# A change to a kernel

A Trainium2 kernel in Tile. Each change is traced through the code before it is run; then its result is given, and at the end why.

## The inputs

From the reference program:

~~~python
kernel_name = 'mk_cond_seq_d1_seqx_r2_a43de0'
~~~

The reference program's inputs, by name, type and shape:

~~~text
x: float32 [16, 512, 512]
cond_1024: float32 [16, 512]
mask_BxSxSx11_ik0: int32 [16, 512, 512, 11]
L0_cond_W_self: float32 [512, 1024]
L0_cond_b_self: float32 [512]
L0_cond_w_bias: float32 [11]
L0_cond_b_bias: float32 []
L0_cond_Wq: float32 [2, 512, 512]
L0_cond_bq: float32 [2, 512]
L0_cond_Wk: float32 [2, 512, 512]
L0_cond_bk: float32 [2, 512]
L0_cond_Wout: float32 [2, 16, 32, 512]
L0_cond_bout: float32 [2, 512]
~~~

## The kernel

This version passes the check below. Parts that the changes do not touch are left out, as marked.

~~~python
from contextlib import ExitStack
import concourse.bass as bass
import concourse.tile as tile
from concourse import mybir
from concourse._compat import with_exitstack
F32 = mybir.dt.float32
I32 = mybir.dt.int32
AF = mybir.ActivationFunctionType
ALU = mybir.AluOpType
AX = mybir.AxisListType
P = 128
NEG = -9000000000000000.0
@with_exitstack
def gat_kernel(
    ctx: ExitStack,
    tc: tile.TileContext,
    xT,
    xn,
    xkvT,
    qT,
    adj,
    wsT,
# ... lines 23 to 33 left out
):
    nc = tc.nc
    B, F, N = xT.shape
    NG, L = adj.shape[3], adj.shape[4]
    H, DH = 16, 32
    C = F // P
    HL = P // DH
    NT = N // P
    BM = B * NG
    S = 2 * NG
    W = H * S
    ND = NG - 1
    WD = H * 2 * ND
    R = P // HL
    HN = (N - NG) // 2
    SCALE = float(1.0 / DH**0.5)
    PSUM = bass.MemoryType.PSUM
    DRAM = bass.MemoryType.DRAM
    const = ctx.enter_context(tc.tile_pool(name="const", bufs=1))
    dram = ctx.enter_context(tc.tile_pool(name="dram", bufs=1, space=DRAM))
    late = ctx.enter_context(tc.tile_pool(name="late", bufs=1))
    load = ctx.enter_context(tc.tile_pool(name="load", bufs=2))
    sfp = ctx.enter_context(tc.tile_pool(name="sfp", bufs=3))
    msk = ctx.enter_context(tc.tile_pool(name="msk", bufs=2))
    ps_s = ctx.enter_context(tc.tile_pool(name="ps_s", bufs=2, space=PSUM))
    acc = {}
    def bank(name):
        return acc["pool"].tile([P, 512], F32, tag="acc", name=name)
    ctx.enter_context(tc.manual_schedule())
    ws_v = const.tile([P, C, F], F32, name="ws_v")
    ws_s = const.tile([P, 4, 2, F // 2], F32, name="ws_s")
    qw = const.tile([P, C, B], F32, name="qw")
    qwD = const.tile([P, 2, B], F32, name="qwD")
    wb_sb = const.tile([P, L], F32, name="wb_sb")
    bb_sb = const.tile([P, 1], F32, name="bb_sb")
    kvn = const.tile([P, C, BM], F32, name="kvn")
    g0 = const.tile([P, C, WD], F32, tag="g", name="g0")
    zero = const.tile([P, HL * 2 * DH], F32, name="zero")
    cq_d = dram.tile([B, H, 2, NG], F32, name="cq_d")
    EARLY = 5
    parts_of = ((0, EARLY), (EARLY, B))
    vw_d = [dram.tile([2, C, (hi - lo) * NG, P], F32, name=f"vw_d{lo}") for lo, hi in parts_of]
    bd_d = [dram.tile([C, hi - lo, 32, HL, 2, DH], F32, name=f"bd_d{lo}") for lo, hi in parts_of]
    g_d = dram.tile([C * C, P, B - 2, WD // C], F32, name="g_d")
    g1_d = dram.tile([C * C, P, WD // C], F32, name="g1_d")
    nz_d = dram.tile([B, N], F32, name="nz_d")
    xs, xns, rss, adjs, nzs, sfs, cqs, gs, vds = {}, {}, {}, {}, {}, {}, {}, {}, {}
    adds, fulls, wts, outs, held, conds, prods = {}, {}, {}, [], [None] * 3, {}, {}
    sums, parts, done, cleared = {}, {}, {}, []
    ksums, fsums, terms, weighs, smalls, cqD, nzD, outsum, outt, whole = [{} for _ in range(10)]
    def behind(one, other):
        if other is not None:
            info = mybir.DependencyInfo(mybir.DependencyClass.Sync, mybir.DependencyReason.DATA)
            tc.add_manual_dep(one.ins, other.ins.name, info, reason="loads in turn")
    def load_x(b, ks=range(C), ins=None):
        if ks[0] == 0:
            if b % 4 == 3:
                t = late.tile([P, B, HL, 2, ND], F32, tag="st", name=f"x{b}").rearrange("p b h d m -> p (b h d m)")
                xs[b] = t[:, : C * N].rearrange("p (c n) -> p c n", c=C)
            else:
                xs[b] = load.tile([P, C, N], F32, tag=f"x{b % 4}", name=f"x{b}", bufs=1)
        at = slice(ks[0], ks[-1] + 1)
        behind(nc.sync.dma_start(xs[b][:, at], xT[b].rearrange("(c p) n -> p c n", p=P)[:, at]), ins)
    def load_xn(b, h, ins=None, js=slice(0, 2)):
        if js.start == 0:
            xns[b, h] = load.tile([P, 2, F], F32, tag="xn", name=f"xn{b}_{h}")
        rows = xn[b].rearrange("(p h j) f -> p h j f", h=2, j=2)[:, h]
        behind(nc.sync.dma_start(xns[b, h][:, js], rows[:, js]), ins)
    def load_adj(b, h, ins=None, ts=slice(0, 2)):
        if ts.start == 0:
            adjs[b, h] = load.tile([P, 2, S * L], I32, tag="adj", name=f"adj{b}_{h}", bufs=3)
        a = adj[b, h * 2 * P : (h + 1) * 2 * P].rearrange("(t p) d m l -> p t (d m l)", p=P)
        behind(nc.sync.dma_start(adjs[b, h][:, ts], a[:, ts]), ins)
    def load_cq(b, ins=None):
        cqs[b] = load.tile([P, 2, HL, S], F32, tag="cq", name=f"cq{b}")
        for p in range(2):
            behind(nc.sync.dma_start(
                cqs[b][bass.ts(p, P // 2)].rearrange("p c h m -> p (c h m)"),
                cq_d[b : b + 1, bass.ts(p, H // 2)].rearrange("b h d m -> b (h d m)").partition_broadcast(P // 2),
            ), ins if p == 0 else None)
    def load_keys(b, ks=range(C), ins=None):
        if ks[0] == 0:
            gs[b] = (gp if b % 2 else const).tile([P, C, WD], F32, tag="g", name=f"g{b}", bufs=1)
        src = g1_d if b == 1 else g_d[:, :, b - 2]
        at = slice(C * ks[0], C * (ks[-1] + 1))
        to = gs[b].rearrange("p c (a w) -> p (c a) w", a=C)[:, at]
        behind(nc.sync.dma_start(to, src.rearrange("x p w -> p x w")[:, at]), ins)
    def load_values(b, ins=None, home=None):
        pool, tag = home or (gp, "vd")
        vds[b] = pool.tile([P, 2, HL, 2, DH], F32, tag=tag, name=f"vd{b}", bufs=1)
        for a in range(HL):
            of = bd_d[b >= EARLY][a // 2 * 2 : a // 2 * 2 + 2, b if b < EARLY else b - EARLY]
            behind(nc.sync.dma_start(
                vds[b][bass.ts(a, R)].rearrange("p c e i g -> p c (e i g)"), of.rearrange("c r e i g -> r c (e i g)")
            ), ins if a == 0 else None)
    def clear_first():
        n = C * EARLY * 32 // P
        nc.gpsimd.dma_start(
            bd_d[0].rearrange("c b r e i g -> (c b r) (e i g)").rearrange("(n p) w -> p n w", p=P),
            zero.unsqueeze(1).to_broadcast([P, n, HL * 2 * DH]),
        )
    def clear_rest(n, ins):
        rows = (B - EARLY) * 8
        to = bd_d[1][n // 2].rearrange("b r e i g -> (b r) (e i g)").rearrange("(n p) w -> p n w", p=rows)
        behind(nc.sync.dma_start(
            to[:, n % 2 * 2 : n % 2 * 2 + 2], zero[:rows].unsqueeze(1).to_broadcast([rows, 2, HL * 2 * DH])
        ), ins)
    def blocks(n):
# ... lines 142 to 144 left out
        for e in range(HL):
            for i in range(2):
                j = (e * S) // 32 + i
                for d in range(2):
                    lo = max(e * S + d * NG, 32 * j)
                    hi = min(e * S + (d + 1) * NG, 32 * j + 32)
                    if lo < hi:
                        m, r = lo - e * S - d * NG, lo - 32 * j
                        found.append((bb[:, r : r + hi - lo, e, i], vv[d, :, m : m + hi - lo, e]))
        return found
    def clears(b):
        at = cleared.count(b)
        cleared.append(b)
        if b < 3 and (b, at) != (0, 0):
            clear_rest(3 * b - 1 + at, done["exp" if at == 1 else "xsum"])
    def spill(n, queue=nc.sync):
        for _ in range(n):
            queue.dma_start(*copies.pop(0))
    def row_sum(b, j):
        if j == 0:
            rss[b] = msk.tile([P, 4], F32, tag="rs", name=f"rs{b}")
        t = xns[b, j // 2]
        nc.scalar.activation(t[:, j % 2], t[:, j % 2], AF.Identity, accum_out=rss[b][:, j : j + 1])
    def row_flag(b):
        t = rss[b, "flag"] = msk.tile([P, 4], F32, tag="nz4", name=f"nz4_{b}")
        nc.gpsimd.tensor_scalar(t, rss[b], 0.0, 0.0, ALU.is_equal, ALU.is_equal)
    def store_nz(b):
        nc.sync.dma_start(nz_d[b].rearrange("(p j) -> p j", j=4), rss.pop((b, "flag")))
    def load_nz(b, ins=None):
        nzs[b] = load.tile([P, N], F32, tag="nz", name=f"nz{b}")
        behind(nc.sync.dma_start(nzs[b], nz_d[b : b + 1].partition_broadcast(P)), ins)
    def row_sums(b):
        t = rss[b] = load.tile([P, 2, F], F32, tag="xn", name=f"rx{b}")[:, 0]
        nc.gpsimd.tensor_add(t, xs[b][:, 0], xs[b][:, 1])
        for k in range(2, C):
            nc.gpsimd.tensor_add(t, t, xs[b][:, k])
    def row_flags(b):
        ps = bank(f"ps_nz{b}")
        for a in range(HL):
            nc.tensor.matmul(ps[bass.ts(a, R), :N], ones[:, :R], rss[b], start=True, stop=True)
        nzs[b] = load.tile([P, N], F32, tag="nz", name=f"nz{b}")
        nc.vector.tensor_scalar(nzs[b], ps[:, :N], 0.0, None, ALU.not_equal)
    def weight_sums():
        (a11, a12), (a21, a22) = [[ws_v[:, 2 * j : 2 * j + 2, bass.ts(i, F // 2)] for j in range(2)] for i in range(2)]
        s1, s2, s3, s4 = (ws_s[:, i] for i in range(4))
        nc.gpsimd.tensor_add(s1, a21, a22)
        nc.gpsimd.tensor_sub(s2, s1, a11)
        nc.gpsimd.tensor_sub(s3, a11, a21)
        nc.gpsimd.tensor_sub(s4, a12, s2)
    def half(l):
        return slice(NG + l * HN, NG + (l + 1) * HN)
    def x_block(b, j, l):
        return xs[b][:, 2 * j : 2 * j + 2, half(l)]
    def x_sum(b, n):
        if b > 0:
            t = xsum.tile([P, 2, HN], F32, tag=f"t{n}", name=f"t{b}_{n}")
        else:
            if n == 1:
                held[0] = sfp.tile([P, C, N], F32, tag="sf", name="t0")
            t = held[0][:, n - 1, : 2 * HN].rearrange("p (k n) -> p k n", k=2)
        sums[b, n] = t
        one, two = {
            1: lambda: (x_block(b, 0, 1), x_block(b, 0, 0)),
            2: lambda: (x_block(b, 1, 1), sums[b, 1]),
            3: lambda: (x_block(b, 1, 1), x_block(b, 0, 1)),
            4: lambda: (x_block(b, 1, 0), sums[b, 2]),
        }[n]()
        done["xsum"] = nc.gpsimd.tensor_sub(t, one, two)
    def product(b, n):
# ... lines 214 to 222 left out
        x = x()
        home = "d" if n == 2 else "c" if n in (3, 5) else "a"
        first, last = n in (1, 2, 5), n in (2, 3, 4)
        if first:
            parts[b, home] = bank(f"ps_{home}{b}")
        for i in range(2):
            for k in range(2):
                for a in range(2):
                    at = i * P + a * P // 2
                    if isinstance(w, tuple):
                        lhs = ws_v[:, 2 * w[1] + k, bass.ds(w[0] * F // 2 + at, P // 2)]
                    else:
                        lhs = ws_s[:, w, k, bass.ds(at, P // 2)]
                    to = parts[b, home][bass.ts(a, P // 2)]
                    nc.tensor.matmul(
# ... lines 238 to 244 left out
    def partial(b, f, l):
        to = block(b, f, l)
        for i in range(2):
            done["partial"] = nc.vector.scalar_tensor_tensor(
                to[:, i], nzs[b][:, half(l)], qw[:, 2 * f + i, b : b + 1], parts[b, "a"][:, bass.ts(i, HN)],
                ALU.mult, ALU.add,
            )
    def block(b, f, l):
        return sfs[b][:, 2 * f : 2 * f + 2, half(l)]
    def joined(b, key, f, l):
        done["joined"] = nc.vector.tensor_add(
            block(b, f, l), parts[b, key][:, : 2 * HN].rearrange("p (i n) -> p i n", i=2), block(b, f, l)
        )
    def new_self(b):
        sfs[b] = sfp.tile([P, C, N], F32, tag="sf", name=f"sf{b}")
        nc.scalar.copy(sfs[b][:, :, :NG], kvn[:, :, bass.ts(b, NG)])
    def mask_mul(b, h, labels=range(11)):
        a = adjs[b, h].rearrange("p t (m l) -> p (t m) l", l=L)
        if labels[0] == 0:
            prods[b, h] = (msk if h == 0 or b == 0 else xsum).tile(
# ... lines 265 to 267 left out
        if b == 0:
            nc.scalar.copy(p[:, :, :L], a)
            nc.gpsimd.tensor_mul(p[:, :, :L], p[:, :, :L], wb_sb.unsqueeze(1).to_broadcast([P, 2 * S, L]))
        else:
            for l in labels:
                nc.scalar.activation(p[:, :, l], a[:, :, l], AF.Identity, scale=wb_sb[:, l : l + 1])
    def mask_count(b, h):
        a = adjs[b, h]
        cond = msk.tile([P, 2 * S], F32, tag="cond", name=f"cond{b}_{h}")
        done["count"] = nc.vector.tensor_reduce(cond, a.rearrange("p t (m l) -> p (t m) l", l=L), AX.X, ALU.add)
        nc.gpsimd.tensor_scalar(prods[b, h][:, :, L], cond, 0.0, NEG, ALU.is_le, ALU.mult)
    def mask_sum(b, h):
        add = conds[b, h] = msk.tile([P, 2 * S], F32, tag="add", name=f"add{b}_{h}")
        done["masks"] = nc.vector.tensor_reduce(add, prods.pop((b, h)), AX.X, ALU.add)
        adds[b, h] = msk.tile([P, HL, S], F32, tag=f"both{h}", name=f"both{b}_{h}")
    def mask_spread(b, h, quarters=range(4)):
        add = conds[b, h]
        for a in quarters:
            p, u = bass.ts(a // 2, P // 2), a % 2
            done["spread"] = nc.scalar.copy(
                adds[b, h][p].rearrange("p (t u) m -> p t u m", u=2)[:, :, u],
                add[bass.ts(u, P // 2)].rearrange("p (t m) -> p t m", t=2),
            )
    def key_block(b, f, c):
        return gs[b].rearrange("p k (q c w) -> p k q c w", q=2, c=2)[:, 2 * f : 2 * f + 2, :, c]
    def feat_block(b, f, l):
        return sfs[b][:, 2 * f : 2 * f + 2, bass.ts(l, N // 2)]
    def key_sum(b, n, engine=nc.gpsimd):
        if (b, n) == (0, 1):
            t = msk.tile([P, H * S], F32, tag="full", name="k0_1")[:, : 4 * WD // HL]
            ksums[b, n] = t.rearrange("p (k q w) -> p k q w", k=2, q=2)
        elif n < 3:
            ksums[b, n] = xsum.tile([P, 2, 2, WD // HL], F32, tag=f"k{n}", name=f"k{b}_{n}")
        to, one, two = {
            1: lambda: (ksums[b, 1], key_block(b, 0, 1), key_block(b, 0, 0)),
            2: lambda: (ksums[b, 2], key_block(b, 1, 1), ksums[b, 1]),
            3: lambda: (key_block(b, 0, 1), key_block(b, 1, 1), key_block(b, 0, 1)),
            4: lambda: (ksums[b, 2], key_block(b, 1, 0), ksums[b, 2]),
        }[n]()
        done["ksum"] = engine.tensor_sub(to, one, two)
    def feat_sum(b, n, engine=nc.gpsimd):
        if n < 4:
            fsums[b, n] = xsum.tile([P, 2, N // 2], F32, tag=f"f{n}", name=f"f{b}_{n}")
        if n == 1:
            engine.tensor_add(fsums[b, 1], feat_block(b, 0, 1), feat_block(b, 1, 1))
            return
        to, one, two = {
            2: lambda: (fsums[b, 2], fsums[b, 1], feat_block(b, 0, 0)),
            3: lambda: (fsums[b, 3], feat_block(b, 0, 0), feat_block(b, 0, 1)),
            4: lambda: (fsums[b, 2], feat_block(b, 1, 0), fsums[b, 2]),
        }[n]()
        done["fsum"] = engine.tensor_sub(to, one, two)
    def pair(name, n):
        return ps_s.tile([P, HL, N // 2], F32, tag=f"s{n % 2}", name=name, bufs=1)
    def wide(t):
        return t[:, :, : HL * S]
    def score_terms(slot, of, keys, ks, first=0, groups=range(4)):
        for g in groups:
            for k in ks:
                for p in range(2):
                    nc.tensor.matmul(
                        slot(g)[bass.ts(p, P // 2), : HL * S].rearrange("p (h m) -> p h m", m=NG)[:, :, 1:],
                        of(k)[:, bass.ds(first + g * P // 2, P // 2)],
                        keys(k, p).rearrange("p (h m) -> p h m", m=ND),
                        start=False, stop=k == ks[-1], skip_group_check=True,
                    )
    def score_product(b, n):
        of, keys, to = {
            1: lambda: (feat_block(b, 0, 0), key_block(b, 0, 0), "a"),
            2: lambda: (feat_block(b, 1, 0), key_block(b, 1, 0), "d"),
            3: lambda: (fsums[b, 2], key_block(b, 1, 1), "c"),
            4: lambda: (feat_block(b, 1, 1), ksums[b, 2], "a"),
            5: lambda: (fsums[b, 1], ksums[b, 1], "c"),
            6: lambda: (fsums[b, 2], ksums[b, 2], "a"),
            7: lambda: (fsums[b, 3], key_block(b, 0, 1), "a"),
        }[n]()
        score_terms(lambda g: terms[b, to][:, g], lambda k: of[:, k], lambda k, q: keys[:, k, q], range(2))
    def by_key(t, c):
        return t[:, c].rearrange("p h m -> p (h m)").unsqueeze(1).to_broadcast([P, HL, HL * S])
    def by_node(b, l):
        return adds[b, l].unsqueeze(2).to_broadcast([P, HL, HL, S])
    def split(t):
        return t.rearrange("p g (h m) -> p g h m", m=S)
    def seed_a(b):
        terms[b, "a"] = pair(f"ps_a{b}", b)
        nc.scalar.activation(wide(terms[b, "a"]), by_key(cqs[b], 0), AF.Copy)
    def seed_d(b):
        terms[b, "d"] = pair(f"ps_d{b}", b + 1)
        nc.scalar.activation(split(wide(terms[b, "d"])), by_node(b, 0), AF.Copy)
    def seed_c(b):
        terms[b, "c"] = accs.tile([P, HL, N // 2], F32, tag="c", name=f"ps_c{b}")
        nc.scalar.activation(wide(terms[b, "c"]), cqD[b].unsqueeze(1).to_broadcast([P, HL, HL * S]), AF.Copy)
    def full_block(b, c, l):
        t = (msk, xsum)[c].tile([P, 2 * S, L + 1], F32, tag="prod", name=f"full{b}_{c}{l}", bufs=1)
        t = whole[c, l] = t.rearrange("p m l -> p (m l)")[:, : HL * HL * S].rearrange("p (g w) -> p g w", g=HL)
        nc.gpsimd.tensor_add(split(t), cqs[b][:, c].unsqueeze(1).to_broadcast([P, HL, HL, S]), by_node(b, l))
    def seed_block(b, c, l, tiles):
        terms[c, l] = tiles
        n = HL // len(tiles)
        for i, t in enumerate(tiles):
            nc.scalar.activation(t[:, :, : HL * S], whole[c, l][:, bass.ts(i, n)], AF.Copy)
    def plain_scores(b, c, l, groups=range(4)):
        n = HL // len(terms[c, l])
        score_terms(
            lambda g: terms[c, l][g // n][:, g % n], lambda k: sfs[b][:, k, bass.ts(l, N // 2)],
            lambda k, q: gs[b][:, k].rearrange("p (q c w) -> p q c w", q=2, c=2)[:, q, c], range(C), groups=groups,
        )
    def weigh_plain(b, c, l, i=0):
        t = terms[c, l][i]
        n = t.shape[1]
        if i == 0:
            new_block(b, c, l)
        f = t[:, :, : HL * S].rearrange("p g (h m) -> p g h m", m=NG)
        mx = soft.tile([P, n, per // HL], F32, tag="mx", name=f"mx{b}_{c}{l}{i}")
        nc.vector.tensor_reduce(mx, f, AX.X, ALU.max)
        at = weighs[b, c, l][:, bass.ts(i, n)]
        nc.vector.tensor_sub(
            at.rearrange("p g (h m) -> p g h m", m=NG), f, mx.unsqueeze(3).to_broadcast([P, n, per // HL, NG])
        )
        nc.scalar.activation(at, at, AF.Exp)
    def total_part(b, c, l, i):
        f = weighs[b, c, l][:, bass.ts(i, 2)].rearrange("p g (h m) -> p (g h) m", m=NG)
        sm = smalls[i] = soft.tile([P, per // 2], F32, tag="sm", name=f"sm{b}_{c}{l}{i}")
        nc.vector.tensor_reduce(sm, f, AX.X, ALU.add)
        nc.vector.reciprocal(sm, sm)
    def normal_part(b, c, l, i, engine):
        f = weighs[b, c, l][:, bass.ts(i, 2)].rearrange("p g (h m) -> p (g h) m", m=NG)
        engine.tensor_mul(f, f, smalls.pop(i).unsqueeze(2).to_broadcast([P, per // 2, NG]))
    def turn_part(b, c, l, i):
        nc.vector.transpose(
            wts[b][:, c, l, bass.ts(i, W // 2)], weighs[b, c, l][:, bass.ts(i, 2)].rearrange("p g w -> p (g w)")
        )
    def key_bias(b):
        cqD[b] = msk.tile([P, HL * S], F32, tag="cqD", name=f"cqD{b}", bufs=1)
        c0, c1 = (cqs[b][:, c].rearrange("p h m -> p (h m)") for c in range(2))
        nc.gpsimd.tensor_sub(cqD[b], c1, c0)
    def new_block(b, c, l):
        t = weighs[b, c, l] = soft.tile([P, HL, HL * S], F32, tag="w", name=f"w{b}_{c}{l}", bufs=4)
        return t
    def taken(b, c, l, ins=None):
        behind(nc.scalar.activation(new_block(b, c, l), wide(terms[b, "a"]), AF.Copy), ins)
    def masked(b, c, l):
        t = split(weighs[b, c, l])
        done["masked"] = nc.gpsimd.tensor_add(t, t, by_node(b, l))
    def lowered(b, c, l):
        done["lowered"] = nc.vector.tensor_add(
            split(new_block(b, c, l)), split(wide(terms[b, "a"])), by_node(b, l)
        )
    def joined_with(b, key, c, l):
        t = weighs[b, c, l]
        done["mixed"] = nc.vector.tensor_add(t, wide(terms[b, key]), t)
    def heads(t):
        return t.rearrange("p g (h m) -> p (g h) m", m=NG)
    per = HL * H // 2
    def weigh(b, c, l, engine=None):
        f = heads(weighs[b, c, l])
        if engine is None:
            mx = terms[b + (c < l), "d"][:, 2 * c + l, bass.ds(HL * S, per)]
        else:
            mx = soft.tile([P, per], F32, tag="mx", name=f"mx{b}_{c}{l}")
        nc.vector.tensor_reduce(mx, f, AX.X, ALU.max)
        done["weigh"] = (engine or nc.vector).tensor_sub(f, f, mx.unsqueeze(2).to_broadcast([P, per, NG]))
    def expo(b, c, l):
        t = weighs[b, c, l]
        done["exp"] = nc.scalar.activation(t, t, AF.Exp)
    def total(b, c, l):
        sm = smalls[b, c, l] = soft.tile([P, per], F32, tag="sm", name=f"sm{b}_{c}{l}")
        nc.vector.tensor_reduce(sm, heads(weighs[b, c, l]), AX.X, ALU.add)
        done["sum"] = nc.vector.reciprocal(sm, sm)
    def normal(b, c, l):
        f = heads(weighs[b, c, l])
        done["normal"] = nc.gpsimd.tensor_mul(
            f, f, smalls.pop((b, c, l)).unsqueeze(2).to_broadcast([P, per, NG])
        )
    def turn(b, c, l):
        if b not in wts:
            wts[b] = work.tile([P, 2, 2, W], F32, tag="wt", name=f"wt{b}")
        done["turn"] = nc.vector.transpose(wts[b][:, c, l], weighs.pop((b, c, l)).rearrange("p g w -> p (g w)"))
    def new_outs(b, homes=None):
        homes = homes or ((accs, "f0"), (accs, "f1"), (accs, "c"))
        tiles = [
            pool.tile([P, 1 + (tag[0] != "f"), 512], F32, tag=tag, name=f"ps_o{b}_{tag}", bufs=1) for pool, tag in homes
        ]
        outsum.setdefault(b, []).extend(t[:, u] for t in tiles for u in range(t.shape[1]))
        return tiles
    def seed_out(b, a):
        done["seeded"] = nc.scalar.activation(
            outsum[b][a].rearrange("p (c n r) -> p c n r", c=2, r=R), spread_out(sfs[b], a), AF.Copy
        )
    def attend(b, spans=((0, 0, 2), (1, 0, 2))):
        vd = vds[b].rearrange("p c e i g -> p c (e i g)")
        pairs, ones = ((1, 2, 1), (5, 2, 3)), ((0, 1, 0), (3, 1, 2), (4, 1, 2), (7, 1, 4))
        runs = (ones, spans[:1]), (pairs, spans), (ones, spans[1:])
        for c, lo, hi, at, n, j in [(*span, *of) for group, those in runs for span in those for of in group]:
            for a in range(HL):
                r = bass.ts(a, R)
                nc.tensor.matmul(
                    outsum[b][a][bass.ds(at // 2 * DH, n * DH), bass.ds(c * N // 2 + lo * P, (hi - lo) * P)].rearrange(
                        "p (n r) -> p n r", r=R
                    ),
                    vd[r, c, bass.ds(at * DH, n * DH)],
                    wts[b][r, c, lo:hi].rearrange("p l (g w) -> p (l g) w", g=HL)[:, :, bass.ts(j, 32)],
                    start=False, stop=n == 1 + (c == 0), skip_group_check=True,
                )
    def spread_out(t, a):
        return t[:, a // 2 * 2 : a // 2 * 2 + 2].rearrange("p c (n u r) -> p c u n r", u=2, r=R)[:, :, a % 2]
    def finish(b, a):
        if b not in outt:
            outt[b] = work.tile([P, C, N], F32, tag="o", name=f"o{b}", bufs=1)
        done["out", a] = nc.vector.scalar_tensor_tensor(
            spread_out(outt[b], a), outsum[b][a].rearrange("p (c n r) -> p c n r", c=2, r=R), 0.0,
            spread_out(xs[b], a), ALU.max, ALU.add,
        )
    def relieve(b, a):
        if b not in outt:
            outt[b] = work.tile([P, C, N], F32, tag="o", name=f"o{b}", bufs=1)
        to = spread_out(outt[b], a)
        nc.scalar.activation(to, outsum[b][a].rearrange("p (c n r) -> p c n r", c=2, r=R), AF.Relu)
    def residual(b, a):
        to = spread_out(outt[b], a)
        nc.gpsimd.tensor_add(to, to, spread_out(xs[b], a))
    def end(b, p, c, engine, us=slice(0, 2)):
        to, of = (
            t[:, 2 * p + c].rearrange("p (n u r) -> p u n r", u=2, r=R)[:, us] for t in (outt[b], xs[b])
        )
        ps = ends[b][p][:, us, bass.ts(c, N // 2)].rearrange("p u (n r) -> p u n r", r=R)
        if engine is nc.vector:
            for u in range(us.stop - us.start):
                nc.vector.scalar_tensor_tensor(to[:, u], ps[:, u], 0.0, of[:, u], ALU.max, ALU.add)
        elif engine is nc.scalar:
            nc.scalar.activation(to, ps, AF.Relu)
        else:
            engine.tensor_add(to, to, of)
    def add_rows(b, p, c, engine):
        to = outt[b][:, 2 * p + c]
        engine.tensor_add(to, to, xs[b][:, 2 * p + c])
    def store(b, cs, ins=None):
        for c in cs:
            behind(nc.sync.dma_start(out[b, bass.ts(c, P)], outt[b][:, c]), ins)
    def feed_a(b):
        t, _ = parts[b] = [accs.tile([P, 512], F32, tag=f"f{i}", name=f"ps_f{b}_{i}") for i in range(2)]
        for i in range(2):
            nc.scalar.activation(t[:, bass.ts(i, HN)], nzs[b][:, half(0)], AF.Copy, scale=qw[:, 2 + i, b : b + 1])
    def feed_d(b):
        for i in range(2):
            nc.scalar.activation(
                parts[b][1][:, bass.ts(i, HN)], nzs[b][:, half(0)], AF.Copy, scale=qwD[:, i, b : b + 1]
            )
    def flag_difference(b):
        nzD[b] = xsum.tile([P, HN], F32, tag="nzD", name=f"nzD{b}")
        nc.gpsimd.tensor_sub(nzD[b], nzs[b][:, half(1)], nzs[b][:, half(0)])
    def feed_c(b):
        for i in range(2):
            nc.scalar.activation(parts[b][1][:, bass.ts(i, HN)], nzD[b], AF.Copy, scale=qw[:, 2 + i, b : b + 1])
    def feed(b, j):
        return parts[b][j][:, : 2 * HN].rearrange("p (i n) -> p i n", i=2)
    def self_product(b, n):
        w, x = {
# ... lines 526 to 534 left out
        for i in range(2):
            for k in range(2):
                for a in range(2):
                    at = i * P + a * P // 2
                    if isinstance(w, tuple):
                        lhs = ws_v[:, 2 * w[1] + k, bass.ds(w[0] * F // 2 + at, P // 2)]
                    else:
                        lhs = ws_s[:, w, k, bass.ds(at, P // 2)]
                    nc.tensor.matmul(
                        parts[b][n in (2, 3, 5)][bass.ts(a, P // 2), bass.ts(i, HN)], lhs, x[:, k],
                        start=False, stop=k == 1, skip_group_check=True,
                    )
    def self_sum(b, n):
        if n < 4:
            sums[b, n] = xsum.tile([P, 2, HN], F32, tag=f"t{n}", name=f"t{b}_{n}")
        to, one, two = {
            1: lambda: (sums[b, 1], x_block(b, 0, 1), x_block(b, 0, 0)),
            2: lambda: (sums[b, 2], x_block(b, 1, 1), sums[b, 1]),
            3: lambda: (sums[b, 3], x_block(b, 1, 1), x_block(b, 0, 1)),
            4: lambda: (sums[b, 2], x_block(b, 1, 0), sums[b, 2]),
        }[n]()
        done["xsum"] = nc.gpsimd.tensor_sub(to, one, two)
    def self_copy(b, f, l):
        done["copied"] = nc.scalar.activation(block(b, f, l), feed(b, 0), AF.Copy)
    def self_join(b, f, l):
        done["joined"] = nc.vector.tensor_add(block(b, f, l), feed(b, 1), block(b, f, l))
    def self_lift(b):
        for i in range(2):
            done["lift"] = nc.vector.scalar_tensor_tensor(
                block(b, 0, 1)[:, i], nzs[b][:, half(1)], qwD[:, i, b : b + 1],
                parts[b][0][:, bass.ts(i, HN)], ALU.mult, ALU.add,
            )
    with tc.tile_pool(name="setup", bufs=1) as sp, tc.tile_pool(name="ps_acc", bufs=4, space=PSUM) as acc["pool"]:
        wq_sb = sp.tile([P, 2, C, F], F32, name="wq_sb")
        wo_sb = sp.tile([P, 2, C, F], F32, name="wo_sb")
        khD = sp.tile([P, 2 * C, B * ND], F32, name="khD")
        kvT = sp.tile([P, C, BM], F32, name="kvT")
        q_sb = sp.tile([P, C, B], F32, name="q_sb")
        sel = sp.tile([P, B], F32, name="sel")
        bs_sb = sp.tile([P, C], F32, name="bs_sb")
        bk_sb = sp.tile([P, 2, C], F32, name="bk_sb")
        bq_sb = sp.tile([P, 2, C], F32, name="bq_sb")
        bqw = sp.tile([P, 2, C], F32, name="bqw")
        bqbd = sp.tile([P, 2, C, DH], F32, name="bqbd")
        ones = sp.tile([P, P], F32, name="ones")
        br_sb = sp.tile([P, F], F32, name="br_sb")
        ws_q = load.tile([P, C, F], F32, tag="x2", name="ws_q", bufs=1)
        wk_sb = [sfp.tile([P, C, F], F32, tag="sf", name=f"wk{d}") for d in range(2)]
        kvD = sfp.tile([P, C, N], F32, tag="sf", name="kvD")[:, :, : B * ND]
        with tc.tile_pool(name="setup_k", bufs=1) as sk:
            xkv = sk.tile([P, C, BM], F32, name="xkv")
            nzk = sk.tile([P, BM], F32, name="nzk")
            rsk = sk.tile([P, BM], F32, name="rsk")
            nc.vector.memset(ones, 1.0)
            ps_q = ps_s.tile([P, 2, 512], F32, tag="s0", name="ps_q4", bufs=1)
# ... lines 590 to 593 left out
            for k in range(C):
                nc.gpsimd.affine_select(
                    out=sel, in_=sel, pattern=[[-1, B]], compare_op=ALU.not_equal, fill=1.0,
                    base=-k * DH, channel_multiplier=1,
                )
            warm = bank("ps_warm")
            for _ in range(7):
                nc.tensor.matmul(warm[:, :P], ones, ones, start=True, stop=True)
            def rows(sb, src, queue=nc.sync):
                queue.dma_start(sb, src.rearrange("(c p) f -> p c f", p=P))
            def kv_rows(k):
                rows(xkv[:, k : k + 1], xkvT[bass.ts(k, P)])
            def weight_rows(k, queue):
                rows(ws_v[:, k : k + 1], wsT[bass.ts(k, P)], queue)
            for k in range(C - 1):
                kv_rows(k)
                weight_rows(k, nc.scalar)
            nc.sync.dma_start(q_sb, qT)
            for k in range(2):
                rows(ws_q[:, 2 * k : 2 * k + 2], wsT[F + 2 * k * P : F + (2 * k + 2) * P])
                if k == 0:
                    kv_rows(C - 1)
            weight_rows(C - 1, nc.sync)
            for d in range(2):
                rows(wk_sb[d], wkT[d])
            nc.sync.dma_start(bs_sb, b_self)
            nc.sync.dma_start(bk_sb, bk)
            for d in range(2):
                rows(wq_sb[:, d], wq[d])
            nc.sync.dma_start(br_sb, b_row.partition_broadcast(P))
            load_x(0)
            nc.sync.dma_start(wb_sb, w_bias.partition_broadcast(P))
            load_adj(0, 0)
            nc.sync.dma_start(bq_sb, bq)
            nc.sync.dma_start(bb_sb, b_bias.partition_broadcast(P))
            for d in range(2):
                rows(wo_sb[:, d], woT[d])
# ... lines 631 to 636 left out
            def kv_terms(fc, k):
                nc.tensor.matmul(
                    kv_ps[fc][:, :BM], ws_v[:, k, bass.ts(fc, P)], xkv[:, k],
                    start=(k == 0), stop=(k == C - 1),
                )
# ... lines 642 to 644 left out
            for k in range(C):
                nc.tensor.matmul(
                    ps_q[bass.ds(k * DH, B), 0], q_sb[:, k], ws_q[:, k], start=True, stop=True
                )
            ps_n = ps_s.tile([P, 2, 512], F32, tag="s1", name="ps_nk", bufs=1)[:, 0]
            nc.tensor.matmul(ps_n[:, :BM], ones, rsk, start=True, stop=True)
            q4 = sk.tile([P, F], F32, name="q4")
# ... lines 652 to 658 left out
            for fc in range(C):
                qp = sk.tile([P, B, NG], F32, tag="qp", name=f"qp{fc}", bufs=4)
                engine = nc.gpsimd if fc else nc.vector
                engine.tensor_mul(
                    qp, nzk.rearrange("p (b m) -> p b m", m=NG),
# ... lines 664 to 677 left out
            def key_rows(d, jc, ks=range(C)):
                if ks[0] == 0 and (d, jc) not in of:
                    of[d, jc] = bank(f"ps_k{d}{jc}")
                ps = of[d, jc]
                for k in ks:
                    for a in range(HL):
                        nc.tensor.matmul(
                            ps[bass.ts(a, R), : B * ND], wk_sb[d][:, k, bass.ds(jc * P + a * R, R)], kvD[:, k],
                            start=(k == 0), stop=(k == C - 1),
                        )
                if len(ks) == C:
                    key_end(d, jc)
            def key_end(d, jc):
                by = bk_sb[:, d, jc : jc + 1]
                nc.vector.tensor_scalar(khD[:, d * C + jc], of[d, jc][:, : B * ND], by, by, ALU.add, ALU.subtract)
            early = ps_s.tile([P, 2, 512], F32, tag="s0", name="ps_k", bufs=1)
            of = {(d, 0): early[:, d] for d in range(2)}
            def bias_terms(d, c):
                t = msk.tile([P, H * S], F32, tag="full", name=f"bqt{d}{c}")[:, :F]
                nc.vector.scalar_tensor_tensor(
                    t, wq_sb[:, d, c], 1.0, br_sb, ALU.mult, ALU.mult, accum_out=bqw[:, d, c : c + 1],
                )
            def biases():
                nc.vector.tensor_add(bqw, bqw, bq_sb)
                for hl in range(HL):
                    nc.scalar.activation(
                        bqbd[bass.ts(hl, DH), :, :, hl], bqw[bass.ts(hl, DH)], AF.Copy, scale=SCALE
                    )
        with tc.tile_pool(name="setup_g", bufs=3) as sg:
# ... lines 707 to 724 left out
            ended = []
            def values(t, ds, k):
                rows = min(P, BM - t * P)
                if k == 0:
# ... lines 729 to 738 left out
            def value_pieces():
                while ended:
                    t, ds, ps = ended.pop()
                    rows = min(P, BM - t * P)
                    v = msk.tile([P, H * S], F32, tag="full", name=f"v{t}{ds[0]}")[:, :F]
# ... lines 744 to 751 left out
            stages = {"c": load.tile([P, 2, F], F32, tag="xn", name="c")}
            nc.gpsimd.memset(stages["c"][:, :, :BM], 0.0)
            def keys(runs):
                pairs = [ps_s.tile([P, 2, 512], F32, tag=f"s{i}", name=f"ps_g{runs[0]}{i}", bufs=1) for i in range(2)]
# ... lines 756 to 773 left out
                for fc, hg, d, lo, hi in runs:
                    n = (hi - lo) * ND
                    if (fc, hg) not in stages:
                        stages[fc, hg] = (late if hg == C - 1 else sg).tile([P, B, HL, 2, ND], F32, tag="st", name=f"st{fc}{hg}")
# ... lines 778 to 792 left out
            def block_product(n):
                product(0, n)
                f, args = {
                    1: (partial, (0, 0, 0)), 2: (joined, (0, "d", 0, 0)), 6: (partial, (0, 0, 1)),
                    7: (partial, (0, 1, 1)), 5: (joined, (0, "c", 1, 1)), 4: (partial, (0, 1, 0)),
                    3: (joined, (0, "c", 0, 1)),
                }[n]
                f(*args)
# ... lines 801 to 831 left out
            for n, runs in enumerate(bursts):
# ... lines 833 to 837 left out
                if n == 0:
                    bo_rows = load.tile([P, C, N], F32, tag="x2", name="bo_rows", bufs=1)
# ... lines 840 to 891 left out
    accs = ctx.enter_context(tc.tile_pool(name="ps_loop", bufs=1, space=PSUM))
    soft = ctx.enter_context(tc.tile_pool(name="soft", bufs=2))
    gp = ctx.enter_context(tc.tile_pool(name="gp", bufs=1))
    xsum = ctx.enter_context(tc.tile_pool(name="xsum", bufs=1))
    work = ctx.enter_context(tc.tile_pool(name="work", bufs=2))
    with tc.manual_schedule():
# ... lines 898 to 901 left out
        for b in range(B - 1):
            one, two, more, further = b > 0, b > 1, b + 1 < B, b + 2 < B
            def at(yes, f, *args):
                if yes:
                    f(*args)
# ... lines 907 to 984 left out
            if b == 1:
                load_keys(2, range(2, 3), done["lowered"])
                total(1, 0, 0)
                normal(1, 0, 0)
            at(more, load_keys, b + 1, range(3, 4), done["sum" if b == 1 else "lowered"])
            at(two, turn, b - 1, 0, 1)
            at(two and more, load_cq, b + 1, done.get("turn"))
# ... lines 992 to 1053 left out
            weigh(b, 1, 0)
            at(one, new_outs, b - 1)
            at(one, seed_out, b - 1, 2)
            at(one, seed_out, b - 1, 3)
            expo(b, 1, 0)
            def rounds(b):
                turn(b, 1, 1)
                at(further, load_adj, b + 2, 0, done["turn"], slice(1, 2))
                if one:
# ... lines 1063 to 1066 left out
                    if b in (3, 4, 5):
                        spill(1)
                    seed_out(b - 1, 0)
                    if more:
                        self_join(b + 1, 0, 1)
                        if further:
                            feat_sum(b + 1, 1)
                        else:
                            full_block(b + 1, 0, 0)
                    seed_out(b - 1, 1)
                total(b, 1, 0)
                at(further, load_adj, b + 2, 1, done["sum"], slice(0, 1))
# ... lines 1079 to 1081 left out
            if one:
                attend(b - 1)
                at(further, feat_sum, b + 1, 2)
                normal(b, 1, 0)
            if more:
                if further:
                    seed_a(b + 1)
                    seed_d(b + 1)
                else:
                    full_block(b + 1, 1, 0)
                    seed_block(b + 1, 0, 0, [pair(f"ps_a{b + 1}", b + 1)])
# ... lines 1093 to 1123 left out
        seed_block(b, 0, 1, [pair("ps_l", 1)])
        ends = {o: new_outs(o, ((accs, "c"),))}
        outt[o] = load.tile([P, C, N], F32, tag="x0", name=f"o{o}", bufs=1)
        seed_out(o, 0)
        seed_out(o, 1)
        load_values(o)
        load_values(b, home=(xsum, "k1"))
        total(b, 0, 0)
        normal(b, 0, 0)
        full_block(b, 1, 1)
        residual(b - 2, 3)
        store(b - 2, range(2, 4))
        plain_scores(b, 0, 1)
        weigh_plain(b, 1, 0)
        ends[o] += new_outs(o, ((ps_s, "s0"),))
        seed_out(o, 2)
        seed_out(o, 3)
        seed_block(b, 1, 1, [accs.tile([P, 2, N // 2], F32, tag=f"f{i}", name=f"ps_e{i}") for i in range(2)])
        attend(o)
        turn(b, 0, 0)
        total(b, 1, 0)
        normal(b, 1, 0)
        plain_scores(b, 1, 1, range(2))
        weigh_plain(b, 0, 1)
        ends[b] = new_outs(b, ((ps_s, "s1"),))
        turn(b, 1, 0)
        for c in range(2):
            end(o, 1, c, nc.scalar)
        seed_out(b, 0)
        seed_out(b, 1)
        total(b, 0, 1)
        normal(b, 0, 1)
        add_rows(o, 1, 0, nc.gpsimd)
        end(o, 0, 0, nc.vector)
        end(o, 0, 1, nc.vector, slice(0, 1))
        ends[b] += new_outs(b, ((ps_s, "s0"),))
        seed_out(b, 3)
        end(o, 0, 1, nc.scalar, slice(1, 2))
        end(o, 0, 1, nc.gpsimd, slice(1, 2))
        store(o, (0, 2, 1))
        plain_scores(b, 1, 1, range(2, 4))
        weigh_plain(b, 1, 1, 0)
        seed_out(b, 2)
        turn(b, 0, 1)
        total_part(b, 1, 1, 0)
        normal_part(b, 1, 1, 0, nc.gpsimd)
        add_rows(o, 1, 1, nc.gpsimd)
        store(o, (3,))
        weigh_plain(b, 1, 1, 1)
        turn_part(b, 1, 1, 0)
        attend(b, ((0, 0, 2), (1, 0, 1)))
        total_part(b, 1, 1, 1)
        normal_part(b, 1, 1, 1, nc.vector)
        turn_part(b, 1, 1, 1)
        spare = const.tile([P, C, WD], F32, tag="g", name=f"o{b}", bufs=1).rearrange("p c w -> p (c w)")
        outt[b] = spare[:, : C * N].rearrange("p (c n) -> p c n", c=C)
        def send(queue, c):
            queue.dma_start(out[b, bass.ts(c, P)], outt[b][:, c])
        for p in (1, 0):
            end(b, p, 0, nc.scalar)
            add_rows(b, p, 0, nc.gpsimd if p else nc.vector)
            send(nc.sync, 2 * p)
        attend(b, ((1, 1, 2),))
        for p in (1, 0):
            end(b, p, 1, nc.vector)
            send(nc.sync, 2 * p + 1)
def kernel(**inputs):
    import numpy as np
    import concourse.bacc as bacc
    from concourse.bass_utils import run_bass_kernel_spmd
    given = {k: np.asarray(v) for k, v in inputs.items()}
    x = given["x"]
    mask = given["mask_BxSxSx11_ik0"]
    w = {k[len("L0_cond_"):]: v for k, v in given.items() if k.startswith("L0_cond_")}
    B, N, F = x.shape
    NG = 20
    def chunked(a):
        return np.moveaxis(a.reshape(*a.shape[:-1], F // P, P), -1, 0)
    host = {
        "xT": x.transpose(0, 2, 1),
        "xn": x,
# ... lines 1205 to 1221 left out
    for name, a in host.items():
        a = np.ascontiguousarray(a)
        arrays[f"in_{name}"] = a
        args.append(nc.dram_tensor(f"in_{name}", a.shape, mybir.dt.from_np(a.dtype), kind="ExternalInput").ap())
    args.append(nc.dram_tensor("out_T", (B, F, N), F32, kind="ExternalOutput").ap())
    with tile.TileContext(nc) as tc:
        gat_kernel(tc, *args)
    r = run_bass_kernel_spmd(nc, [arrays], core_ids=[0])
    return np.ascontiguousarray(np.asarray(r.results[0]["out_T"]).transpose(0, 2, 1))
~~~

## The check

Each version is built for the chip and then run in the instruction-level simulator with its race detector on. The run must end, and the outputs must be finite and agree with the reference within bounds. A version can fail by a data race, a semaphore race, a deadlock, NaN or inf, wrong values, a read of memory that it has not written, or a refusal by the build. The simulator fills memory that was never written with NaN and refuses most reads of bytes that still belong to an earlier tile. Tile gives a tile its slot at its first write; tiles of one tag take their slots in the order in which the code first writes them, while other ready work may be reordered; a deadlock over slots is found when the kernel is built.

## Change 1, to the kernel above

~~~diff
--- before.py
+++ after.py
@@ -80,7 +80,7 @@
     xs, xns, rss, adjs, nzs, sfs, cqs, gs, vds = {}, {}, {}, {}, {}, {}, {}, {}, {}
     adds, fulls, wts, outs, held, conds, prods = {}, {}, {}, [], [None] * 3, {}, {}
     sums, parts, done, cleared = {}, {}, {}, []
-    ksums, fsums, terms, weighs, smalls, cqD, nzD, outsum, outt, whole = [{} for _ in range(10)]
+    ksums, fsums, terms, weighs, smalls, cqD, nzD, outsum, outt, whole, lasts = [{} for _ in range(11)]
     def behind(one, other):
         if other is not None:
             info = mybir.DependencyInfo(mybir.DependencyClass.Sync, mybir.DependencyReason.DATA)
@@ -387,9 +387,10 @@
         nc.scalar.activation(at, at, AF.Exp)
     def total_part(b, c, l, i):
         f = weighs[b, c, l][:, bass.ts(i, 2)].rearrange("p g (h m) -> p (g h) m", m=NG)
-        sm = smalls[i] = soft.tile([P, per // 2], F32, tag="sm", name=f"sm{b}_{c}{l}{i}")
+        sm = soft.tile([P, per // 2], F32, tag="sm", name=f"sm{b}_{c}{l}{i}")
+        smalls[i] = terms[c, l][i][:, 0, bass.ds(HL * S, per // 2)] if i else sm
         nc.vector.tensor_reduce(sm, f, AX.X, ALU.add)
-        nc.vector.reciprocal(sm, sm)
+        nc.vector.reciprocal(smalls[i], sm)
     def normal_part(b, c, l, i, engine):
         f = weighs[b, c, l][:, bass.ts(i, 2)].rearrange("p g (h m) -> p (g h) m", m=NG)
         engine.tensor_mul(f, f, smalls.pop(i).unsqueeze(2).to_broadcast([P, per // 2, NG]))
@@ -454,7 +455,16 @@
         done["seeded"] = nc.scalar.activation(
             outsum[b][a].rearrange("p (c n r) -> p c n r", c=2, r=R), spread_out(sfs[b], a), AF.Copy
         )
-    def attend(b, spans=((0, 0, 2), (1, 0, 2))):
+    def new_last(b, i):
+        tile_ = ps_s.tile([P, 2, 512], F32, tag=f"s{1 - i}", name=f"ps_o{b}_{i}", bufs=1)
+        lasts.setdefault(b, []).append(tile_)
+    def seed_last(b, p, c):
+        nc.scalar.activation(sums_of(b, p, c), rows_of(sfs[b], 2 * p + c), AF.Copy)
+    def place(b, a, c):
+        if b in lasts:
+            return lasts[b][c][:, a // 2, bass.ts(a % 2, N // 2)]
+        return outsum[b][a][:, bass.ts(c, N // 2)]
+    def attend(b, spans=((0, 0, 2 * HL), (1, 0, 2 * HL))):
         vd = vds[b].rearrange("p c e i g -> p c (e i g)")
         pairs, ones = ((1, 2, 1), (5, 2, 3)), ((0, 1, 0), (3, 1, 2), (4, 1, 2), (7, 1, 4))
         runs = (ones, spans[:1]), (pairs, spans), (ones, spans[1:])
@@ -462,11 +472,9 @@
             for a in range(HL):
                 r = bass.ts(a, R)
                 nc.tensor.matmul(
-                    outsum[b][a][bass.ds(at // 2 * DH, n * DH), bass.ds(c * N // 2 + lo * P, (hi - lo) * P)].rearrange(
-                        "p (n r) -> p n r", r=R
-                    ),
+                    place(b, a, c)[bass.ds(at // 2 * DH, n * DH), lo * R : hi * R].rearrange("p (n r) -> p n r", r=R),
                     vd[r, c, bass.ds(at * DH, n * DH)],
-                    wts[b][r, c, lo:hi].rearrange("p l (g w) -> p (l g) w", g=HL)[:, :, bass.ts(j, 32)],
+                    wts[b][r, c].rearrange("p l (g w) -> p (l g) w", g=HL)[:, lo:hi, bass.ts(j, 32)],
                     start=False, stop=n == 1 + (c == 0), skip_group_check=True,
                 )
     def spread_out(t, a):
@@ -486,11 +494,15 @@
     def residual(b, a):
         to = spread_out(outt[b], a)
         nc.gpsimd.tensor_add(to, to, spread_out(xs[b], a))
+    def rows_of(t, a):
+        return t[:, a].rearrange("p (n u r) -> p u n r", u=2, r=R)
+    def sums_of(b, p, c):
+        if b in lasts:
+            return lasts[b][c][:, p].rearrange("p (u n r) -> p u n r", u=2, r=R)
+        return ends[b][p][:, :, bass.ts(c, N // 2)].rearrange("p u (n r) -> p u n r", r=R)
     def end(b, p, c, engine, us=slice(0, 2)):
-        to, of = (
-            t[:, 2 * p + c].rearrange("p (n u r) -> p u n r", u=2, r=R)[:, us] for t in (outt[b], xs[b])
-        )
-        ps = ends[b][p][:, us, bass.ts(c, N // 2)].rearrange("p u (n r) -> p u n r", r=R)
+        to, of = (rows_of(t, 2 * p + c)[:, us] for t in (outt[b], xs[b]))
+        ps = sums_of(b, p, c)[:, us]
         if engine is nc.vector:
             for u in range(us.stop - us.start):
                 nc.vector.scalar_tensor_tensor(to[:, u], ps[:, u], 0.0, of[:, u], ALU.max, ALU.add)
@@ -1145,25 +1157,25 @@
         normal(b, 1, 0)
         plain_scores(b, 1, 1, range(2))
         weigh_plain(b, 0, 1)
-        ends[b] = new_outs(b, ((ps_s, "s1"),))
+        new_last(b, 0)
         turn(b, 1, 0)
         for c in range(2):
             end(o, 1, c, nc.scalar)
-        seed_out(b, 0)
-        seed_out(b, 1)
+        seed_last(b, 0, 0)
+        seed_last(b, 1, 0)
         total(b, 0, 1)
         normal(b, 0, 1)
         add_rows(o, 1, 0, nc.gpsimd)
         end(o, 0, 0, nc.vector)
         end(o, 0, 1, nc.vector, slice(0, 1))
-        ends[b] += new_outs(b, ((ps_s, "s0"),))
-        seed_out(b, 3)
+        new_last(b, 1)
+        seed_last(b, 0, 1)
         end(o, 0, 1, nc.scalar, slice(1, 2))
         end(o, 0, 1, nc.gpsimd, slice(1, 2))
         store(o, (0, 2, 1))
         plain_scores(b, 1, 1, range(2, 4))
         weigh_plain(b, 1, 1, 0)
-        seed_out(b, 2)
+        seed_last(b, 1, 1)
         turn(b, 0, 1)
         total_part(b, 1, 1, 0)
         normal_part(b, 1, 1, 0, nc.gpsimd)
@@ -1171,7 +1183,7 @@
         store(o, (3,))
         weigh_plain(b, 1, 1, 1)
         turn_part(b, 1, 1, 0)
-        attend(b, ((0, 0, 2), (1, 0, 1)))
+        attend(b, ((0, 0, 8), (1, 0, 6)))
         total_part(b, 1, 1, 1)
         normal_part(b, 1, 1, 1, nc.vector)
         turn_part(b, 1, 1, 1)
@@ -1179,11 +1191,12 @@
         outt[b] = spare[:, : C * N].rearrange("p (c n) -> p c n", c=C)
         def send(queue, c):
             queue.dma_start(out[b, bass.ts(c, P)], outt[b][:, c])
-        for p in (1, 0):
-            end(b, p, 0, nc.scalar)
-            add_rows(b, p, 0, nc.gpsimd if p else nc.vector)
-            send(nc.sync, 2 * p)
-        attend(b, ((1, 1, 2),))
+        end(b, 1, 0, nc.scalar)
+        add_rows(b, 1, 0, nc.gpsimd)
+        send(nc.sync, 2)
+        end(b, 0, 0, nc.vector)
+        send(nc.sync, 0)
+        attend(b, ((1, 6, 8),))
         for p in (1, 0):
             end(b, p, 1, nc.vector)
             send(nc.sync, 2 * p + 1)
~~~

### Trace

1. The diff, hunk by hunk.
- Dicts: adds `lasts`.
- `total_part`: for `i=1` the reciprocal goes to PSUM, `terms[1, 1][1][:, 0, bass.ds(HL * S, per // 2)]`, tile `ps_e1`, tag `f1`.
- `new_last`, `seed_last`, `place`: two `[P, 2, 512]` tiles on `s1`, `s0`; one per `c`, bank chosen by `a // 2`, column half by `a % 2`. Spans count groups of `R` columns.
- `attend` matmul: output through `place`, moving operand sliced after the rearrange.
- `rows_of`, `sums_of`, `end`: views factored out.
- Tail: `new_outs`/`seed_out` for the last `b` become `new_last`/`seed_last`; spans `(0,0,8),(1,0,6)`, then `(1,6,8)`; `end(b, 0, 0)` moves to VectorE.

2. Constants. `NG = 20`, `S = 40`, `HL = 4`, `R = 32`, `HL * S = 160`, `per = 32`, `W = 640`. A 512-column bank viewed as `(c n r)` with `c * N // 2` offsets gives `N = 512`. `wts[b]` is `[P, 2, 2, 640]`; `(l g)` has 8 entries of 160 columns. The loop lines that are left out are not traced.

3. Do the new spans equal the old ones for earlier `b`? Old `(c, 0, 2)`: columns `c*256 + 0..256`, eight groups. New `(c, 0, 8)`: `outsum[b][a][:, bass.ts(c, 256)]`, then `0:256`, groups `0:8`. Identical addresses. Merging `(l g)` is contiguous: step 640 = 4 × 160.

4. Are the groups read by the first `attend(b, ...)` written? Span `(1, 0, 6)` reads `wts[b][r, 1]` groups 0 to 5. Groups 0 to 3 come from `turn(b, 1, 0)`. Groups 4 and 5 are `l=1`, columns 0 to 320, written by `turn_part(b, 1, 1, 0)` with `bass.ts(0, W // 2)`, directly before the call. Groups 6 and 7 come from `turn_part(b, 1, 1, 1)`, before `attend(b, ((1, 6, 8),))`. Spans 0:6 and 6:8 cover `c=1` once each. With one span, `spans[:1]` gives `ones`, `pairs` runs, `spans[1:]` is empty: all six entries. With two spans, each `c` gets `ones` once and `pairs` once.

5. Layout agreement. `spread_out(t, a)[:, c]` is chunk `a//2*2 + c`, `u = a % 2`. `place(b, a, c)` is `lasts[b][c]`, bank `p = a // 2`, columns `u*256 + n*32 + r`. `sums_of(b, p, c)` views that bank as `(u n r)`, and `seed_last` and `end` pair it with chunk `2 * p + c` through `rows_of`. Seed, product and read agree. All four `(p, c)` are seeded before the first `attend(b)`, and all four chunks are ended and sent: 2, 0, 3, 1. Chunk 0 now gets max and add in one `scalar_tensor_tensor`, replacing Relu plus `add_rows`.

6. Slots. `new_last(b, 0)` uses `s1`, `new_last(b, 1)` uses `s0`, with the same shape, `bufs=1` and code positions as before. `seed_last(b, 0, 1)` on ScalarE needs `ends[o][1]` released; its readers `end(o, 1, c, nc.scalar)` come earlier on that queue. `s1` needs `ps_l` released by `weigh_plain(b, 0, 1)`, also earlier. No cycle appears.

7. The reciprocal in PSUM. `ps_e1` is `[P, 2, 256]` fp32, one bank; columns 160 to 176 of group 0 lie outside the 160 score columns. VectorE writes 16 fp32 values, a 4-byte dtype. The reader for `i=1` is `normal_part(b, 1, 1, 1, nc.vector)`, with one PSUM input and one SBUF input. The GpSimd call uses `i=0`, where `smalls[0]` is `sm` in SBUF. The matmuls into `ps_e1` are ordered before, since `weigh_plain(b, 1, 1, 1)` reads their output on VectorE and feeds `f`. No later tile in the tail takes `f1`. Write precedes read under the same tile name.

8. Written-bits. Every `attend` matmul has `start=False` onto a ScalarE seed. The Trainium skill, PSUM — Partial Sum Buffer, states that such a matmul adds only where the bit is set, and that only a first-flagged matmul clears bits. Does the new layout touch columns with a different state? Before, `a=0,1` filled all 512 columns of both `s1` banks and `a=2,3` both `s0` banks, over all four quadrants (`at // 2 * DH` = 0, 0, 32, 64, 64, 96). Now the same four banks, columns and quadrants are written. No printed tail line sets `start=True`, so the set of bytes and their bits is unchanged.

9. Row tiles. In `attend`, `r = bass.ts(a, R)` slices both operands at partitions `32a`, so each `a` is a separate row tile, and `for a in range(HL)` is the innermost loop. Old targets: `outsum[b][0..3]`, four different banks, one per row tile. New targets for `(c, at) = (0, 0)`:
- `a=0`: `lasts[b][0]` bank 0, partitions 0 to 32, columns 0 to 256.
- `a=1`: bank 0, partitions 0 to 32, columns 256 to 512.
- `a=2`, `a=3`: bank 1, the same two halves.
Row tiles 0 and 1 therefore write one bank and one quadrant in consecutive instructions, and so do 2 and 3. The same holds for the middle entry `at=5` (partitions 64 to 128) and for the last span `(1, 6, 8)`, columns 192 to 256 and 448 to 512.

10. Is anything between them? The PSUM page cited above says different row tiles may not access one bank at the same time, that software must synchronise them, and that disjoint columns still collide. The Trainium skill, TensorE: Matmul & The Clock Gate, says matmuls on distinct row groups run concurrently, starting about 4 ns apart; start and end order do not prevent overlap. Tile gives two TensorE instructions queue order only, which does not suffice across row tiles. The two outputs share no bytes, and no `behind` call is attached. `skip_group_check=True` stands unchanged on the call and adds no wait. Nothing printed closes this conflict.

11. Other engines on these banks. `end(b, 1, 0, nc.scalar)` reads bank 1 of `lasts[b][0]`, `end(b, 0, 0, nc.vector)` reads bank 0, and the final `attend` writes `lasts[b][1]`: three separate places, each cross-engine pair tracked by Tile. This separation is the purpose of the layout, and it is what put two row tiles in one bank.

12. Weighing. Indices, seeds, slots, written-bits and the PSUM reciprocal close. The open fault is step 9: adjacent matmuls from different row tiles into one bank and quadrant, on every schedule, first in `attend(b, ((0, 0, 8), (1, 0, 6)))` at `a=0`, `a=1`. The forecast is a PSUM bank conflict reported as a data race. A refusal at build for the same cause is the second possibility; a pass would need the detector to treat these matmuls as ordered.

Verdict before the run: it fails with a data race (chance of passing: 24 in 100).

### Result

The version failed with a data race.

~~~text
PsumBankConflict: PSUM bank conflict (core 0): PE WRITE(ps_o15_0_7384) and the earlier PE WRITE(ps_o15_0_7384) both use PSUM bank 2, partitions 0-31, and nothing orders them: the earlier instruction is PE instruction #3883 and engine PE is only synchronized with PE instructions through #3866. PSUM collision: two Tensor Engine matmuls from different row tiles (stationary operands at SBUF partitions 0 and 32, tiling mode 32x32) write the same PSUM bank quadrant (partitions 0-31 and 0-31) without ordering. The PE array runs different row tiles of one tiling mode concurrently; on trn2 this is NRT error 1004 (PSUM_COLLISION) at 4 or more fp32 columns per matmul and silently wrong sums at 1-2 columns.
Prior Instruction I-7439 :  PE Matmult wait:S[Activation_49]>=935 out=[dt.float32@ps_o15_0_7384_set:[[1024, 32], [1, 256]]] in=[dt.float32@wt15_7357_set:[[2560, 32], [160, 8], [1, 32]], dt.float32@vd15_7251_set:[[512, 32], [1, 32]]] start_tensor_calc=False stop_tensor_calc=False tile_size=(32, 32) tile_position=(0, 0) 
Current Instruction I-7440 :  PE Matmult wait:S[DMAHW5_49]>=976 out=[dt.float32@ps_o15_0_7384_set+256:[[1024, 32], [1, 256]]] in=[dt.float32@wt15_7357_set+81920:[[2560, 32], [160, 8], [1, 32]], dt.float32@vd15_7251_set+16384:[[512, 32], [1, 32]]] start_tensor_calc=False stop_tensor_calc=False tile_size=(32, 32) tile_position=(32, 0) 
~~~

## Trying a fix

Step 9 found it: I-7439 and I-7440 are the `a=0` and `a=1` matmuls, tile positions (0, 0) and (32, 0), into bank 2 of `ps_o15_0`, partitions 0-31. A repair needs another engine's access to that bank between the two row tiles, in both `attend` calls.

~~~diff
--- before.py
+++ after.py
@@ -459,16 +459,16 @@
         tile_ = ps_s.tile([P, 2, 512], F32, tag=f"s{1 - i}", name=f"ps_o{b}_{i}", bufs=1)
         lasts.setdefault(b, []).append(tile_)
-    def seed_last(b, p, c):
-        nc.scalar.activation(sums_of(b, p, c), rows_of(sfs[b], 2 * p + c), AF.Copy)
+    def seed_last(b, p, c, us=slice(0, 1)):
+        nc.scalar.activation(sums_of(b, p, c)[:, us], rows_of(sfs[b], 2 * p + c)[:, us], AF.Copy)
     def place(b, a, c):
         if b in lasts:
             return lasts[b][c][:, a // 2, bass.ts(a % 2, N // 2)]
         return outsum[b][a][:, bass.ts(c, N // 2)]
-    def attend(b, spans=((0, 0, 2 * HL), (1, 0, 2 * HL))):
+    def attend(b, spans=((0, 0, 2 * HL), (1, 0, 2 * HL)), which=range(HL)):
         vd = vds[b].rearrange("p c e i g -> p c (e i g)")
         pairs, ones = ((1, 2, 1), (5, 2, 3)), ((0, 1, 0), (3, 1, 2), (4, 1, 2), (7, 1, 4))
         runs = (ones, spans[:1]), (pairs, spans), (ones, spans[1:])
         for c, lo, hi, at, n, j in [(*span, *of) for group, those in runs for span in those for of in group]:
-            for a in range(HL):
+            for a in which:
                 r = bass.ts(a, R)
                 nc.tensor.matmul(
@@ -1184,5 +1184,9 @@
         weigh_plain(b, 1, 1, 1)
         turn_part(b, 1, 1, 0)
-        attend(b, ((0, 0, 8), (1, 0, 6)))
+        attend(b, ((0, 0, 8), (1, 0, 6)), (0, 2))
+        for c in range(2):
+            for p in range(2):
+                seed_last(b, p, c, slice(1, 2))
+        attend(b, ((0, 0, 8), (1, 0, 6)), (1, 3))
         total_part(b, 1, 1, 1)
         normal_part(b, 1, 1, 1, nc.vector)
@@ -1197,7 +1201,10 @@
         end(b, 0, 0, nc.vector)
         send(nc.sync, 0)
-        attend(b, ((1, 6, 8),))
+        attend(b, ((1, 6, 8),), (1, 3))
         for p in (1, 0):
-            end(b, p, 1, nc.vector)
+            end(b, p, 1, nc.vector, slice(1, 2))
+        attend(b, ((1, 6, 8),), (0, 2))
+        for p in (1, 0):
+            end(b, p, 1, nc.vector, slice(0, 1))
             send(nc.sync, 2 * p + 1)
 def kernel(**inputs):
~~~

Row tiles 0 and 2 use different banks, as do 1 and 3. Between the pairs, ScalarE seeds the second half of each of the four banks; in the last span, VectorE reads the finished half first. Tile's same-bank waits between engines carry the order to TensorE. Every half is still seeded once before its products. The main risk is a missed wait at disjoint columns; a second fault hidden behind the first is less likely. A pass is probable. Chance of passing: 84 in 100.

The patched version passed the check.

The pass bears out the cause and the added waits: ScalarE seeds and VectorE reads separate row tiles 0 and 2 from 1 and 3, a cure in the simulator, though the patched version was not run on a chip. "A repair needs another engine's access" is too strong: the passing kernel gives each row tile its own bank. The split by `c` stays; overlap between the two pairs of row tiles is given up. No run tested either order alone.

## Why change 1 failed

The rule, from the message and from the Trainium skill, PSUM — Partial Sum Buffer, which agree: different row tiles of one tiling mode may not write one bank and quadrant unordered, whatever the columns. In the passing kernel, `outsum[b][a]` protected this matmul by giving each `a` a bank of its own: `new_outs` hands out `t[:, u]`, 512 fp32 each.

A chip would be harmed: that skill page reports an error from 4 fp32 columns per matmul, and these write 256 for `(0, 0, 8)`, 192 for `(1, 0, 6)` and 64 in the last span (not run on a chip).

The trace in hindsight. Steps 9 and 10 decided it. Two statements are false. Step 5 gives chunk 0 "one `scalar_tensor_tensor`"; `end` on VectorE issues one for each `u`, so two, which changes no value. The other is step 8, "only a first-flagged matmul clears bits"; the PSUM page says a PE transpose of 1- or 2-byte elements clears them whatever its flag. No printed line issues one. Step 8 also left the starting state of the bits to left-out lines, and step 11's "purpose of the layout" was a guess. The failing run settled step 12's doubts: the build accepted the kernel and the detector treated the matmuls as unordered. The patched version keeps the `lasts` layout and the PSUM reciprocal of step 7, and its pass supports steps 5 to 8 on values, slots and bits in the simulator.

To carry over. When a change remaps the PSUM output of matmuls whose operands start at different 32-partition offsets, list the bank and quadrant that each row tile writes; two row tiles of one tiling mode in one bank and quadrant need an order beyond TensorE's queue order, even at disjoint columns; waits on another engine's access to that bank between them can give it.
